# Rescheduling the last stages of a fused attention and mixture-of-experts kernel: earlier expert results, gate and SiLU, and the tail's PSUM copies moved to the vector engine

A Trainium2 kernel in raw Bass, reviewed for correctness before it was run.

## The reference

~~~python
import numpy as np
import jax
import jax.numpy as jnp
def _softmax(x, axis=-1):
    return jax.nn.softmax(x, axis=axis)
def _gelu(x):
    return jax.nn.gelu(x, approximate=True)
def _silu(x):
    return jax.nn.silu(x)
def _sigmoid(x):
    return jax.nn.sigmoid(x)
def _layernorm(x, axis=-1, eps=1e-05):
    m = jnp.mean(x, axis=axis, keepdims=True)
    v = jnp.var(x, axis=axis, keepdims=True)
    return (x - m) / jnp.sqrt(v + eps)
def _scatter_add(tgt, idx, src, axis=0):
    return tgt.at[idx].add(src)
def _segment_sum(src, seg, n):
    return jax.ops.segment_sum(src, seg, n)
kernel_name = 'mk_recurrent_d1_jaxref_r8_f9e0ab'
def setup_inputs(seed: int=0):
    np.random.seed(seed)
    _w = jnp.asarray
    def _L0_attn_setup():
        import jax, jax.numpy as jnp
        import numpy as np
        B, S, D, H = (2, 256, 128, 16)
        HD = D // H
        key = jax.random.key(seed)
        ks = jax.random.split(key, 5)
        x = jax.random.normal(ks[0], (B, S, D), dtype=jnp.float32)
        qk_w = jax.random.normal(ks[1], (D, 2 * D), dtype=jnp.float32) * 0.02
        qk_b = jnp.zeros((2 * D,), dtype=jnp.float32)
        v_w = jax.random.normal(ks[2], (D, D), dtype=jnp.float32) * 0.02
        cproj_w = jax.random.normal(ks[3], (D, D), dtype=jnp.float32) * 0.02
        resid_gain = jnp.ones((1, H, 1, 1), dtype=jnp.float32)
        skip_gain = jnp.ones((1, H, 1, 1), dtype=jnp.float32)
        centre_gain = jnp.ones((1, H, 1, 1), dtype=jnp.float32)
        return {'x': x, 'qk_w': qk_w, 'qk_b': qk_b, 'v_w': v_w, 'cproj_w': cproj_w, 'resid_gain': resid_gain, 'skip_gain': skip_gain, 'centre_gain': centre_gain}
    _L0_attn_in = _L0_attn_setup()
    def _L0_ffn_setup():
        import jax, jax.numpy as jnp
        import numpy as np
        CAPACITY_FACTOR = 1.25
        key = jax.random.key(seed)
        k1, k2, k3, k4 = jax.random.split(key, 4)
        B, S, D, E, H = (2, 256, 128, 16, 512)
        inputs = jax.random.normal(k1, (B, S, D), dtype=jnp.float32)
        gate_w = jax.random.normal(k2, (E, D), dtype=jnp.float32) / np.float32(np.sqrt(D))
        w1 = jax.random.normal(k3, (E, D, H), dtype=jnp.float32) / np.float32(np.sqrt(D))
        w2 = jax.random.normal(k4, (E, H, D), dtype=jnp.float32) / np.float32(np.sqrt(H))
        return {'inputs': inputs, 'gate_w': gate_w, 'w1': w1, 'w2': w2}
    _L0_ffn_in = _L0_ffn_setup()
    _d = {'L0_attn_x': _L0_attn_in['x'], 'L0_attn_qk_w': _L0_attn_in['qk_w'], 'L0_attn_qk_b': _L0_attn_in['qk_b'], 'L0_attn_v_w': _L0_attn_in['v_w'], 'L0_attn_cproj_w': _L0_attn_in['cproj_w'], 'L0_attn_resid_gain': _L0_attn_in['resid_gain'], 'L0_attn_skip_gain': _L0_attn_in['skip_gain'], 'L0_attn_centre_gain': _L0_attn_in['centre_gain'], 'L0_ffn_gate_w': _L0_ffn_in['gate_w'], 'L0_ffn_w1': _L0_ffn_in['w1'], 'L0_ffn_w2': _L0_ffn_in['w2']}
    _x0 = _d['L0_attn_x']
    _d['L0_attn_x'] = jax.random.normal(jax.random.fold_in(jax.random.key(seed), 1), (4, 512, 128), dtype=_x0.dtype)
    del _x0
    return _d
def reference(L0_attn_x, L0_attn_qk_w, L0_attn_qk_b, L0_attn_v_w, L0_attn_cproj_w, L0_attn_resid_gain, L0_attn_skip_gain, L0_attn_centre_gain, L0_ffn_gate_w, L0_ffn_w1, L0_ffn_w2):
    def _L0_attn_ref(x, qk_w, qk_b, v_w, cproj_w, resid_gain, skip_gain, centre_gain):
        import jax, jax.numpy as jnp
        import numpy as np
        B, S, D, H = (2, 256, 128, 16)
        HD = D // H
        b, s, d = x.shape
        h, hd = (H, d // H)
        qk = x @ qk_w + qk_b
        q, k = jnp.split(qk, 2, axis=-1)
        v = x @ v_w
        q = q.reshape(b, s, h, hd).transpose(0, 2, 1, 3)
        k = k.reshape(b, s, h, hd).transpose(0, 2, 1, 3)
        v = v.reshape(b, s, h, hd).transpose(0, 2, 1, 3)
        scores = jnp.einsum('bhqd,bhkd->bhqk', q, k) / jnp.sqrt(jnp.float32(hd))
        causal = jnp.tril(jnp.ones((s, s), dtype=bool))
        neg = jnp.finfo(scores.dtype).min
        scores = jnp.where(causal, scores, neg)
        attn = jax.nn.softmax(scores, axis=-1)
        row = jnp.arange(1, s + 1, dtype=jnp.float32)
        uniform = jnp.tril(jnp.ones((s, s), dtype=jnp.float32) / row[:, None])
        eye = jnp.eye(s, dtype=jnp.float32)
        new_attn = resid_gain * attn + skip_gain * eye[None, None] - centre_gain * uniform[None, None]
        out = jnp.einsum('bhqk,bhkd->bhqd', new_attn, v)
        out = out.transpose(0, 2, 1, 3).reshape(b, s, d)
        out = out @ cproj_w
        return out
    def _L0_ffn_ref(inputs, gate_w, w1, w2):
        import jax, jax.numpy as jnp
        import numpy as np
        CAPACITY_FACTOR = 1.25
        orig_shape = inputs.shape
        D = orig_shape[-1]
        tokens = inputs.reshape(-1, D)
        T = tokens.shape[0]
        E = gate_w.shape[0]
        C = int(CAPACITY_FACTOR * T / E)
        logits = tokens @ gate_w.T
        probs = jax.nn.softmax(logits, axis=-1)
        expert_idx = jnp.argmax(probs, axis=-1)
        mask = jax.nn.one_hot(expert_idx, E, dtype=jnp.int32)
        locations = jnp.cumsum(mask, axis=0) - 1
        mask = mask * (locations < C)
        loc_oh = jax.nn.one_hot(locations, C, dtype=probs.dtype)
        sec_mask = mask[:, :, None].astype(probs.dtype) * loc_oh
        combine_weights = probs[:, :, None] * sec_mask
        dispatch = jnp.einsum('tec,td->ecd', sec_mask, tokens)
        h = jax.nn.relu(jnp.einsum('ecd,edh->ech', dispatch, w1))
        expert_out = jnp.einsum('ech,ehd->ecd', h, w2)
        ans = jnp.einsum('tec,ecd->td', combine_weights, expert_out)
        return ans.reshape(orig_shape)
    x = L0_attn_x
    xn = _layernorm(x, axis=-1)
    s = _L0_attn_ref(xn, L0_attn_qk_w, L0_attn_qk_b, L0_attn_v_w, L0_attn_cproj_w, L0_attn_resid_gain, L0_attn_skip_gain, L0_attn_centre_gain)
    g = _silu(_L0_ffn_ref(xn, L0_ffn_gate_w, L0_ffn_w1, L0_ffn_w2))
    x = x + s * g
    return x
_drawn_inputs = setup_inputs
def setup_inputs(seed=0):
    import zlib
    import numpy as np
    out = dict(_drawn_inputs(seed))
    spreads = {'L0_attn_qk_b': (0.0, 0.8),
     'L0_attn_resid_gain': (1.0, 0.6),
     'L0_attn_skip_gain': (1.0, 0.6),
     'L0_attn_centre_gain': (1.0, 0.6)}
    factors = {'L0_attn_qk_w': 8.0,
     'L0_attn_v_w': 8.0,
     'L0_attn_cproj_w': 8.0,
     'L0_ffn_gate_w': 8.0,
     'L0_ffn_w1': 8.0,
     'L0_ffn_w2': 8.0}
    for name, (base, spread) in spreads.items():
        noise = np.random.default_rng([zlib.crc32(name.encode()), seed]).standard_normal(out[name].shape)
        drawn = base * np.exp(spread * noise) if base else spread * noise
        out[name] = jnp.asarray(drawn.astype(out[name].dtype))
    for name, factor in factors.items():
        out[name] = (out[name] * factor).astype(out[name].dtype)
    return out
~~~

## The kernel before

This version passed the check below.

Parts that the change does not touch are left out, as marked.

~~~python
from contextlib import ExitStack
import numpy as np
import concourse.bass as bass
from concourse import mybir
F32 = mybir.dt.float32
BF16 = mybir.dt.bfloat16
I32 = mybir.dt.int32
U32 = mybir.dt.uint32
ALU = mybir.AluOpType
ACT = mybir.ActivationFunctionType
AX = mybir.AxisListType
P = 128
NEG = -1.0e30
ONE_ONE = float(np.array([0x3F803F80], np.uint32).view(np.float32)[0])
DROPPED = 1.0e6
def attention_moe_block(nc, x, qk_w, qk_b, v_w, cproj_w, resid_gain, skip_gain, centre_gain, gate_w, w1, w2, out):
    B, S, D = x.shape
    H = resid_gain.shape[1]
    HD = D // H
    E, _, F = w1.shape
    T = B * S
    CAP = int(1.25 * T / E)
    NT = T // P
    QT = S // P
    G = 4
    NG = H // G
    FC = F // P
    SLOTS = E * CAP
    SB = SLOTS // P
    PAIRS = 6
    R = PAIRS * HD
    MR = R + 3
    S1N = 2 * G + G // 2 + 1
    S2N = 2 * G + G // 2
    VB = (NT + 2) // 3
    WR = 3
    PART_PAIRS = ((0, 0), (0, 1), (1, 0), (1, 1), (0, 2), (2, 0))
    SCALE = float(HD) ** -0.5
    assert D == P and S == 4 * P and HD == 8 and H == 16 and SLOTS % P == 0
    K = B * NG
    LAG = 2
    STAGES = range(-LAG, K)
    SILU_AT = 13
    tasks = {}
    def place(kind, arg, stage, step):
        tasks.setdefault((stage, step), []).append((kind, arg))
    V_AHEAD = VB
    for i in range(V_AHEAD, VB):
        place("v", i, -2, i + 1)
    place("prefix", 0, -2, 0)
    place("route_a", 0, -2, 2)
    place("route_b", 0, -2, 5)
    for t in range(NT):
        place("scatter", t, *divmod(-2 * S1N + 9 + t, S1N))
    place("qk", 1, 0, 3)
    place("qk_low", 1, 0, 4)
    place("place", 1, 0, 4)
    for b in range(2, B):
        place("qk", b, (b - 1) * NG - 1, 3)
        place("qk_low", b, (b - 1) * NG - 1, 4)
        place("place", b, (b - 1) * NG, 4)
    for k in range(K):
        place("maxT", k, k - 1, 1)
        place("max_low", k, k - 1, 2)
    for k in range(1, K):
        for kb, step in enumerate((0, 2, 4, 5)):
            place("weigh", (k - 1, kb), k, step)
        place("copy_o", k - 1, k, 6)
        place("oT", k - 1, k, 8)
    for b in range(B):
        place("cum", b, b * NG, 9)
    place("slots_load", 0, 1, 4)
    for i in range(SB // 4):
        place("slotT", i, 2, 5 + i)
    at = 3
    for stage, n in zip(range(3, 9), (3, 3, 3, 3, 2, 2)):
        for j in range(n):
            e = at - 3
            at += 1
            step = j * 8 // n
            place("hid", (e, 0), stage, step)
            place("hid", (e, 1), stage, step + 1)
            place("res", e, stage, step + 3)
    for i in range(SB // 4):
        place("resT", i, 9, 1 + i)
    place("clear", 0, 2, 9)
    for t in range(NT):
        place("gather", t, *divmod(10 * S1N + 11 * t // 8, S1N))
    for b in range(B):
        place("gate", b, 12, 2 * b + 1)
        if b:
            place("prefix", b, (b - 1) * NG + 1, 0)
    place("attT", 0, SILU_AT, ("late", 4))
    place("proj", 0, SILU_AT, ("late", 8))
    for b in range(1, B - 1):
        place("attT", b, K - 3 + b, 3)
        place("proj", b, K - 3 + b, 7)
    def stage_order(k):
        order, late = [], []
        for i in range(S1N):
            if k >= 0 and i < S2N:
                order.append(("s2", i))
            if k + LAG < K:
                (late if k == SILU_AT else order).append(("s1", i))
            order += tasks.get((k, i), ())
            late += tasks.get((k, ("late", i)), ())
        if k == SILU_AT:
            order.append(("silu", 0))
        return order + late
    orders = {k: stage_order(k) for k in STAGES}
    uses = ["columns", "xT0", "q0", "k0"] + [f"xT{b}" for b in range(1, B)] + [f"v{i}" for i in range(V_AHEAD)]
    for k in STAGES:
        for kind, arg in orders[k]:
            if kind == "qk":
                uses += [f"q{arg}", f"k{arg}"]
            elif kind == "hid":
                uses.append(f"hid{arg[0]}_{arg[1]}")
            elif kind == "route_b":
                uses.append("route")
            elif kind in ("v", "maxT", "slotT", "res", "resT", "oT", "cum", "attT", "proj"):
                uses.append(f"{kind}{arg}")
    uses += [f"oT{K - 1}", f"attT{B - 1}", f"proj{B - 1}"]
    use_of = {name: n for n, name in enumerate(uses)}
    with ExitStack() as ctx:
        def sb(name, shape, dt=F32):
            return ctx.enter_context(nc.sbuf_tensor(name, shape, dt))
        def sem(name):
            return ctx.enter_context(nc.semaphore(name))
        def dram(name, shape, dt):
            return nc.dram_tensor(name, shape, dt, kind="Internal").ap()
# ... lines 131 to 151 left out
        warm = sb("warm", [P, 1])
        oT_sb = sb("oT_sb", [P, 2, S])
        att_T = sb("att_T", [P, S])
        y_sb = rest
        wqk = sb("wqk", [P, 2, HD, H])
        wqk_raw = att_T[:, 0:2 * D]
        brow_raw = att_T[0:1, 2 * D:4 * D]
        wvg = sb("wvg", [P, D + E])
        wc = sb("wc", [P, D])
# ... lines 161 to 190 left out
        def bank(name):
            return ctx.enter_context(nc.psum_tensor(name, [P, 512], F32))
# ... lines 193 to 243 left out
        masked = sem("masked")
        weighed = sem("weighed")
        o_copied = sem("o_copied")
        nm_hi_ready = sem("nm_hi_ready")
        nm_mid_ready = sem("nm_mid_ready")
# ... lines 249 to 259 left out
        def take(name):
            n = use_of[name]
            if n >= 2:
                nc.tensor.wait_ge(mi_free[n % 2], n // 2)
            return mi_bank[n % 2]
        def full(name):
            return mi_full[use_of[name] % 2]
        def free(name):
            return mi_free[use_of[name] % 2]
        def wait_full(eng, name):
            eng.wait_ge(full(name), use_of[name] // 2 + 1)
            return mi_bank[use_of[name] % 2]
        def wait_free(eng, name):
            eng.wait_ge(free(name), use_of[name] // 2 + 1)
        def wait_x_turned(eng, b):
            wait_free(eng, f"xT{b}")
        def placed_dmas(b):
            return PAIRS + (1 if b >= 2 else 0)
        def query_blocks(g, i):
            if i < 2 * G:
                return [(g * G + i % G, QT - 1 - i // G)]
            if i < S1N - 1:
                return [(g * G + 2 * (i - 2 * G) + j, 1) for j in range(2)]
            return [(g * G + j, 0) for j in range(G)]
        def split_lo(eng, engine, b):
            for i in range(2):
                eng.wait_ge(mid_ready, 2 * b + i + 1)
                engine.tensor_tensor(parts[:, i, 2, :], rest[:, i, :], parts[:, i, 1, :], ALU.subtract)\
                    .then_inc(lo_ready, 1)
        block = ctx.enter_context(nc.Block())
        @block.sync
        def _(sp):
            for b in range(B):
                sp.dma_start(x_sb[:, b * QT:(b + 1) * QT, :], x[b].rearrange("(t p) d -> p t d", p=P))\
                    .then_inc(x_loaded[b], 16)
            sp.dma_start(wvg[:, 0:D], v_w).then_inc(wv_loaded, 16)
            sp.dma_start(wc[:, :], cproj_w).then_inc(wc_loaded, 16)
            for i, gain in enumerate((resid_gain, skip_gain, centre_gain)):
                sp.dma_start(gains[:, i, :], gain.rearrange("a h b c -> (a b c) h").to_broadcast([P, H]))\
                    .then_inc(gains_loaded, 16)
            by_part = parts[:, :, :, :].rearrange("p i c t -> p (i c) t")
            def place_parts(b):
                par = b % 2
                if b >= 2:
                    sp.wait_ge(s2_full, (b - 1) * NG * S2N)
                    sp.dma_start(qs[R:MR, par], qs[64:64 + MR - R, par]).then_inc(parts_placed[b], 16)
                else:
                    sp.wait_ge(q_filled[b], 1)
                    sp.wait_ge(k_filled, b + 1)
                for row, (cq, ck) in enumerate(PART_PAIRS):
                    if row == 0:
                        sp.wait_ge(hi_ready, 2 * b + 2)
# ... lines 312 to 322 left out
            def place_max(k):
                sp.wait_ge(nm_lo_ready, k + 1)
                b, g = divmod(k, NG)
                sp.dma_start(max_rows[k].rearrange("c h (t q) -> (h t) c q", q=P), negm[:, k % 2]).then_inc(max_stored[k % 2], 16)
                sp.wait_ge(max_stored[k % 2], 16 * (k // 2 + 1))
# ... lines 328 to 337 left out
            for k in STAGES:
                for kind, arg in orders[k]:
# ... lines 340 to 343 left out
                    elif kind == "slots_load":
                        sp.wait_ge(scattered, 16 * NT)
                        sp.dma_start(slot_sb[:, :, :], slot_rows.rearrange("(k p) d -> p k d", p=P))\
                            .then_inc(slots_loaded, 16)
                    elif kind == "res" and arg + WR < E:
                        load_expert(arg + WR)
                    elif kind == "resT" and arg == SB // 4 - 1:
                        for i in range(SB // 4):
                            wait_free(sp, f"resT{i}")
                        sp.dma_start(result_rows.rearrange("(k p) d -> p k d", p=P), slot_sb[:, :, :])\
                            .then_inc(results_stored, 16)
# ... lines 355 to 360 left out
        def _(pool):
# ... lines 362 to 385 left out
            def scatter(t):
# ... lines 387 to 389 left out
                pool.indirect_dma_start(
                    slot_rows, bass.IndirectOffsetOnAxis(ap=idx[:, t:t + 1].bitcast(U32), axis=0),
                    xn[:, t, :], None, bounds_check=SLOTS - 1, oob_is_err=False).then_inc(scattered, 16)
            def gather(t):
                if t == 0:
                    pool.wait_ge(fg_cleared, 1)
# ... lines 396 to 418 left out
            def mask_probs(k, bank):
                blocks = probs[:, k % 2, :, :].rearrange("p u (c q) -> p (u c) q", q=P)
                for n, first, apart in ((G, 0, QT), (2 * G, G * QT, QT), (2 * G, G * QT + 3, QT), (S2N, 2 * G * QT, 2)):
                    if n == bank + 1:
                        pool.wait_ge(s2_free, k * S2N + n)
                        v = blocks[:, first:first + apart * (G - 1) + 1:apart, :]
                        nc.gpsimd.affine_select(out=v, in_=v, compare_op=ALU.is_ge, fill=0.0, base=0,
                                                pattern=[[0, G], [1, P]], channel_multiplier=-1).then_inc(masked, 1)
            def gate(b):
                pool.wait_ge(gathered[b], 16 * QT)
                if b == 0:
# ... lines 430 to 433 left out
            for k in STAGES:
                for kind, arg in orders[k]:
# ... lines 436 to 446 left out
                    elif kind == "gather":
                        gather(arg)
                    elif kind == "gate":
                        gate(arg)
        @block.scalar
        def _(act):
            act.dma_start(wqk_raw, qk_w).then_inc(wqk_loaded, 16)
            act.dma_start(gate_sb[:, :], gate_w).then_inc(small_loaded, 16)
            act.dma_start(brow_raw, qk_b.rearrange("(o n) -> o n", o=1)).then_inc(small_loaded, 16)
            act.wait_ge(const_step, 4)
            nc.scalar.activation(warm[:, :], onesf[:, 0:1], ACT.Sqrt)
            act.wait_ge(small_loaded, 32)
            nc.scalar.activation(brow[:, :, :, :], brow_raw.rearrange("o (i h d) -> o i d h", i=2, h=H), ACT.Copy)\
                .then_inc(brow_turned, 1)
            act.wait_ge(wqk_loaded, 16)
            nc.scalar.activation(wqk[:, :, :, :], wqk_raw.rearrange("p (i h d) -> p i d h", i=2, h=H), ACT.Copy)\
                .then_inc(wqk_turned, 1)
            def deviation(turn):
                act.wait_ge(var_ready, turn + 1)
                ts = slice(turn * QT, NT if turn else QT)
                nc.scalar.activation(rstd[:, 1, ts], rstd[:, 0, ts], ACT.Sqrt).then_inc(std_ready, 1)
            def copy_xT(b):
                m = wait_full(act, f"xT{b}")
                nc.scalar.activation(xnT[b], m[:, :], ACT.Copy).then_inc(free(f"xT{b}"), 1)
            def split_hi(b):
                if b:
                    act.wait_ge(parts_placed[b - 1], 16 * placed_dmas(b - 1))
                else:
                    wait_free(act, "columns")
                for i, n in enumerate("qk"):
                    m = wait_full(act, f"{n}{b}")
                    nc.scalar.activation(parts[:, i, 0, :], m[:, :], ACT.Identity,
                                         bias=bias[:, i:i + 1]).then_inc(hi_ready, 1)
            def split_mid(b):
                for i, n in enumerate("qk"):
                    wait_free(act, f"{n}{b}")
                    nc.scalar.activation(parts[:, i, 1, :], rest[:, i, :], ACT.Copy).then_inc(mid_ready, 1)
            deviation(0)
            m = wait_full(act, "columns")
            nc.scalar.activation(wvg[:, D:D + E], m[:, 0:E], ACT.Copy).then_inc(wvg_ready, 1)
            nc.scalar.activation(bias[:, :], m[:, E:E + 2], ACT.Copy).then_inc(free("columns"), 1)
            copy_xT(0)
            deviation(1)
            split_hi(0)
            split_mid(0)
            for b in range(1, B):
                copy_xT(b)
            act.wait_ge(ones_filled, 1)
            def copy_values(i):
                m = wait_full(act, f"v{i}")
                n = min(3, NT - 3 * i)
                vg = m[:, 0:n * (D + E)].rearrange("p (t c) -> p t c", t=n)
                nc.scalar.activation(v_aug[:, 3 * i:3 * i + n, :, 0:HD],
                                     vg[:, :, 0:D].rearrange("p t (h d) -> p t h d", h=H), ACT.Copy).then_inc(v_ready, 1)
                nc.scalar.activation(lg[:, 3 * i:3 * i + n, :], vg[:, :, D:D + E], ACT.Copy).then_inc(free(f"v{i}"), 1)
            for i in range(V_AHEAD):
                copy_values(i)
            def exponential(k, i):
                n = k * S2N + i
                if i == 0 and k >= 2:
                    act.wait_ge(weighed, k - 1)
                act.wait_ge(s2_full, n + 1)
                nc.scalar.activation(probs[:, k % 2, i, :], s2_bank[n % 3][:, :], ACT.Exp,
                                     scale=SCALE).then_inc(s2_free, 1)
            def copy_o(k):
                act.wait_ge(weighed, k + 1)
                if k >= 2:
                    wait_full(act, f"oT{k - 2}")
                nc.scalar.activation(oT_sb[:, k % 2, :], o_bank[:, :], ACT.Copy).then_inc(o_copied, 1)
            def copy_attT(b):
                m = wait_full(act, f"attT{b}")
                nc.scalar.activation(att_T[:, :], m[:, :], ACT.Copy).then_inc(free(f"attT{b}"), 1)
            def part(k, kind, arg):
                if kind == "s2":
                    exponential(k, arg)
                elif kind == "v":
                    copy_values(arg)
                elif kind == "route_a":
                    act.wait_ge(gate_shift_ready, 1)
                    nc.scalar.activation(rt[:, 1], rt[:, 0], ACT.Exp).then_inc(gate_exp_ready, 1)
                elif kind == "qk":
                    split_hi(arg)
                elif kind == "qk_low":
                    split_mid(arg)
                elif kind == "slotT":
                    m = wait_full(act, f"slotT{arg}")
                    nc.scalar.activation(slot_xT[:, arg * 4 * P:(arg + 1) * 4 * P], m[:, :], ACT.Copy)\
                        .then_inc(free(f"slotT{arg}"), 1)
                elif kind == "hid":
                    e, c = arg
                    m = wait_full(act, f"hid{e}_{c}")
                    nc.scalar.activation(hid[:, e % 2, 2 * c:2 * c + 2, :],
                                         m[:, 0:2 * CAP].rearrange("p (c s) -> p c s", c=2), ACT.Relu)\
                        .then_inc(free(f"hid{e}_{c}"), 1)
                elif kind == "copy_o":
                    copy_o(arg)
                elif kind == "maxT":
                    m = wait_full(act, f"maxT{arg}")
                    if arg >= 2:
                        act.wait_ge(max_stored[arg % 2], 16 * (arg // 2))
                    nc.scalar.activation(negm[:, arg % 2, 0, :], m[0:G * QT, 0:P], ACT.Copy, scale=-1.0)\
                        .then_inc(nm_hi_ready, 1)
                elif kind == "max_low":
                    wait_free(act, f"maxT{arg}")
                    nc.scalar.activation(negm[:, arg % 2, 1, :], mrest[:, :], ACT.Copy).then_inc(nm_mid_ready, 1)
                elif kind == "silu":
                    for b in range(B):
                        act.wait_ge(gated, b + 1)
                        nc.scalar.activation(fg[:, b * QT:(b + 1) * QT, :], fg[:, b * QT:(b + 1) * QT, :], ACT.Silu)\
                            .then_inc(silu_ready, 1)
                elif kind == "attT":
                    copy_attT(arg)
            for k in STAGES:
                for kind, arg in orders[k]:
                    part(k, kind, arg)
            copy_o(K - 1)
            copy_attT(B - 1)
        @block.tensor
        def _(pe):
            pe.wait_ge(consts_ready, 1)
            pe.wait_ge(small_loaded, 32)
            m = take("columns")
            nc.tensor.transpose(m[:, 0:E], gate_sb[:, :], identf[0:E, 0:E])
            pe.wait_ge(brow_turned, 1)
            for i in range(2):
                col = brow[:, i].rearrange("o d h -> o (d h)")
                mm = nc.tensor.matmul(m[:, E + i:E + i + 1], col, identf[0:1, 0:1], start=True, stop=True,
                                      skip_group_check=True)
            mm.then_inc(full("columns"), 1)
            def turn_x(b):
                pe.wait_ge(xn_ready[b], 1)
                m = take(f"xT{b}")
                for t in range(QT):
                    mm = nc.tensor.transpose(m[:, t * P:(t + 1) * P], xn[:, b * QT + t, :], identf[:, :])
                mm.then_inc(full(f"xT{b}"), 1)
            def project_qk(b):
                for i, n in enumerate("qk"):
                    m = take(f"{n}{b}")
                    wait_x_turned(pe, b)
# ... lines 586 to 620 left out
            def scores_by_query(k, i):
                b, g = divmod(k, NG)
                n = k * S1N + i
                if i == 0 and g == 0:
                    pe.wait_ge(parts_placed[b], 16 * placed_dmas(b))
                if n >= 2:
# ... lines 627 to 629 left out
                w = (blocks[0][1] + 1) * P
                for j, (h, qt) in enumerate(blocks):
                    nc.tensor.matmul(pt[:, j * w:(j + 1) * w], qs[:, b % 2, h, qt * P:(qt + 1) * P],
                                     ks[:, b % 2, h, 0:w], start=(j == 0), stop=False, skip_group_check=True)
# ... lines 634 to 638 left out
            def scores_by_key(k, i):
                b, g = divmod(k, NG)
                n = k * S2N + i
                if i == 0:
# ... lines 643 to 649 left out
                elif i < 2 * G:
                    blocks = [(h0 + i - G, 1, 0), (h0 + i - G, 3, 3 * P)]
                else:
                    blocks = [(h0 + 2 * (i - 2 * G), 2, 0), (h0 + 2 * (i - 2 * G) + 1, 2, 2 * P)]
                for h, kb, at in blocks:
                    w = S - kb * P
                    mm = nc.tensor.matmul(pt[:, at:at + w], ks[:, b % 2, h, kb * P:(kb + 1) * P],
                                          qs[:, b % 2, h, kb * P:S], start=True, stop=True, skip_group_check=True)
                mm.then_inc(s2_full, 1)
            def probs_of(par, j, kb):
                if kb == 0:
                    return probs[:, par, j, :]
                if kb == 1:
                    return probs[:, par, G + j, 0:3 * P]
                if kb == 3:
                    return probs[:, par, G + j, 3 * P:4 * P]
                return probs[:, par, 2 * G + j // 2, (j % 2) * 2 * P:(j % 2 + 1) * 2 * P]
            def weigh_values(k, kb):
                b, g = divmod(k, NG)
                pe.wait_ge(s2_free, k * S2N + (G, 2 * G, S2N, 2 * G)[kb])
                pe.wait_ge(masked, 4 * k + (1, 2, 4, 3)[kb])
                if kb == 0:
                    if k == 0:
                        pe.wait_ge(o_filled, 1)
                    else:
                        pe.wait_ge(o_copied, k)
                for j in range(G):
                    mm = nc.tensor.matmul(o_bank[32 * j:32 * j + HD + 1, kb * P:S], v_aug[:, b * QT + kb, g * G + j, :],
                                          probs_of(k % 2, j, kb), start=(kb == 0), stop=(kb == QT - 1),
                                          skip_group_check=True)
                if kb == QT - 1:
                    mm.then_inc(weighed, 1)
            def turn_o(k):
                m = take(f"oT{k}")
                pe.wait_ge(o_copied, k + 1)
                for t in range(QT):
                    mm = nc.tensor.transpose(m[:, t * P:(t + 1) * P], oT_sb[:, k % 2, t * P:(t + 1) * P], identf[:, :])
                mm.then_inc(full(f"oT{k}"), 1)
            def sum_values(b):
                m = take(f"cum{b}")
                pe.wait_ge(vpre_ready, 2 * b + 2)
                va = v_aug[:, b * QT:(b + 1) * QT, :, 0:HD].rearrange("p t h d -> p (t h) d")
                nc.tensor.matmul(m[:, :], upto[:, :], va, start=True, stop=False, skip_group_check=True)
                nc.tensor.matmul(m[:, P:2 * P], onesf[:, :], va[:, 0:H, :], start=False, stop=False,
                                 skip_group_check=True)
                nc.tensor.matmul(m[:, 2 * P:4 * P], onesf[:, :], v_pre[:, :, :].rearrange("p t d -> p (t d)"),
                                 start=False, stop=True, skip_group_check=True).then_inc(full(f"cum{b}"), 1)
            def turn_max(k):
                m = take(f"maxT{k}")
                pe.wait_ge(s1_free, (k + 1) * S1N)
                nc.tensor.transpose(m[0:G * QT, 0:P], mx[:, k % 2].rearrange("p h t -> p (h t)"), identf[:, :])\
                    .then_inc(full(f"maxT{k}"), 1)
# ... lines 702 to 727 left out
            def turn_attn(b):
                m = take(f"attT{b}")
                pe.wait_ge(attn_ready, (b + 1) * NG)
                for t in range(QT):
                    mm = nc.tensor.transpose(m[:, t * P:(t + 1) * P], attn[:, b * QT + t, :], identf[:, :])
                mm.then_inc(full(f"attT{b}"), 1)
            def project_attn(b):
                m = take(f"proj{b}")
                wait_free(pe, f"attT{b}")
                if b == 0:
                    pe.wait_ge(wc_loaded, 16)
                for t in range(QT):
                    mm = nc.tensor.matmul(m[:, t * P:(t + 1) * P], att_T[:, t * P:(t + 1) * P], wc[:, :],
                                          start=True, stop=True, skip_group_check=True)
                mm.then_inc(full(f"proj{b}"), 1)
            def part(k, kind, arg):
                if kind == "s2":
                    scores_by_key(k, arg)
                elif kind == "s1":
                    scores_by_query(k + LAG, arg)
                elif kind == "v":
                    project_v(arg)
                elif kind == "route_b":
                    count_ahead()
                elif kind == "weigh":
                    weigh_values(*arg)
                elif kind == "qk":
                    project_qk(arg)
# ... lines 756 to 760 left out
                elif kind == "res":
                    expert_result(arg)
                elif kind == "resT":
                    if arg == 0:
                        for e in (E - 2, E - 1):
                            wait_free(pe, f"res{e}")
                    turn_blocks(f"resT{arg}", lambda s: slot_xT[:, s * P:(s + 1) * P], 4 * arg)
                elif kind == "oT":
                    turn_o(arg)
                elif kind == "cum":
                    sum_values(arg)
                elif kind == "maxT":
                    turn_max(arg)
                elif kind == "attT":
                    turn_attn(arg)
                elif kind == "proj":
                    project_attn(arg)
            for k in STAGES:
                for kind, arg in orders[k]:
                    part(k, kind, arg)
            for kb in range(QT):
                weigh_values(K - 1, kb)
            turn_o(K - 1)
            turn_attn(B - 1)
            project_attn(B - 1)
        @block.vector
        def _(dve):
            ln = [0]
            def ln_count(ins):
                ln[0] += 1
                ins.then_inc(ln_step, 1)
                return ln[0]
            def deviations(batches):
                tiles = range(batches[0] * QT, (batches[-1] + 1) * QT)
                ts = slice(tiles[0], tiles[-1] + 1)
                for t in tiles:
                    if t % QT == 0:
                        dve.wait_ge(x_loaded[t // QT], 16)
                    n = ln_count(nc.vector.bn_stats(stats[:, t, :], x_sb[:, t, :]))
                first = n - len(tiles) + 1
                for j, t in enumerate(tiles):
                    dve.wait_ge(ln_step, first + j)
                    n = ln_count(nc.vector.bn_aggr(mv[:, t, :], stats[:, t, :]))
                dve.wait_ge(ln_step, n)
                turn = 0 if batches[0] == 0 else 1
                nc.vector.tensor_scalar(rstd[:, 0, ts], mv[:, ts, 1], 1e-5, None, ALU.add).then_inc(var_ready, 1)
                dve.wait_ge(std_ready, turn + 1)
# ... lines 808 to 816 left out
            def split_rest(b):
                for i, n in enumerate("qk"):
                    m = wait_full(dve, f"{n}{b}")
                    dve.wait_ge(hi_ready, 2 * b + i + 1)
                    nc.vector.scalar_tensor_tensor(out=rest[:, i, :], in0=m[:, :], scalar=bias[:, i:i + 1],
                                                   in1=parts[:, i, 0, :], op0=ALU.add, op1=ALU.subtract)\
                        .then_inc(free(f"{n}{b}"), 1)
            def normalise_x(b):
                dve.wait_ge(rstd_ready, 2 if b else 1)
                for t in range(b * QT, (b + 1) * QT):
                    ins = nc.vector.tensor_scalar(xn[:, t, :], x_sb[:, t, :], mv[:, t, 0:1], rstd[:, 0, t:t + 1],
# ... lines 828 to 835 left out
            for b in range(2, B):
                normalise_x(b)
            nc.vector.memset(o_bank[:, :], 0.0).then_inc(o_filled, 1)
            steps = [0]
            def step(ins):
                steps[0] += 1
                ins.then_inc(route_step, 1)
                dve.wait_ge(route_step, steps[0])
            def by_token(v):
                return v.rearrange("p (t o) -> p t o", o=1).to_broadcast([P, NT, E])
            def by_expert(v):
                return v.rearrange("p (o e) -> p o e", o=1).to_broadcast([P, NT, E])
# ... lines 848 to 861 left out
            def number_slots():
# ... lines 863 to 867 left out
                nc.vector.tensor_tensor(rt[:, 2], m[:, 0:NT * E].rearrange("p (t e) -> p t e", e=E), onehot[:, :, :],
                                        ALU.mult).then_inc(free("route"), 1)
                wait_free(dve, "route")
                step(nc.vector.tensor_reduce(rtc[:, 5, :], rt[:, 2], AX.X, ALU.add))
# ... lines 872 to 894 left out
            def normalise(k):
                b, g = divmod(k, NG)
                m = wait_full(dve, f"oT{k}")
                ov = m[:, :].rearrange("p (t j r) -> p t j r", t=QT, j=G)
                nc.vector.reciprocal(rec[:, :, :], ov[:, :, :, HD]).then_inc(norm_step, 1)
# ... lines 900 to 903 left out
                weight = recg[:, :, :].rearrange("p t (j o) -> p t j o", o=1).to_broadcast([P, QT, G, HD])
                nc.vector.tensor_tensor(onorm[:, :, :, :], ov[:, :, :, 0:HD], weight, ALU.mult).then_inc(free(f"oT{k}"), 1)
                wait_free(dve, f"oT{k}")
                if g == 0:
                    dve.wait_ge(base_ready, b + 1)
                av = attn[:, b * QT:(b + 1) * QT, g * G * HD:(g + 1) * G * HD].rearrange("p t (j d) -> p t j d", j=G)
                nc.vector.tensor_tensor(av, av, onorm[:, :, :, :], ALU.add).then_inc(attn_ready, 1)
            def take_off_means(b):
# ... lines 912 to 915 left out
                nc.vector.tensor_tensor(cum_part[:, :, :, :].rearrange("p t h d -> p (t h) d"),
                                        m[:, :].rearrange("p (n d) -> p n d", d=HD), gain, ALU.mult)\
                    .then_inc(free(f"cum{b}"), 1)
                wait_free(dve, f"cum{b}")
                dve.wait_ge(skip_ready, b + 1)
# ... lines 921 to 923 left out
            def finish(b):
                m = wait_full(dve, f"proj{b}")
                dve.wait_ge(silu_ready, b + 1)
                if b >= 2:
                    dve.wait_ge(y_stored[b % 2], 16 * (b // 2))
                fv = fg[:, b * QT:(b + 1) * QT, :].rearrange("p t d -> p (t d)")
                nc.vector.tensor_tensor(y_sb[:, b % 2, :], m[:, :], fv, ALU.mult).then_inc(free(f"proj{b}"), 1)
                wait_free(dve, f"proj{b}")
                xv = x_sb[:, b * QT:(b + 1) * QT, :].rearrange("p t d -> p (t d)")
                nc.vector.tensor_tensor(y_sb[:, b % 2, :], y_sb[:, b % 2, :], xv, ALU.add).then_inc(y_ready, 1)
            def part(k, kind, arg):
                if kind == "s1":
                    row_maxima(k + LAG, arg)
                elif kind == "route_a":
                    choose_experts()
# ... lines 939 to 942 left out
                elif kind == "res":
                    m = wait_full(dve, f"res{arg}")
                    nc.vector.tensor_copy(slot_xT[:, arg * CAP:(arg + 1) * CAP], m[:, 0:CAP]).then_inc(free(f"res{arg}"), 1)
                elif kind == "resT":
                    m = wait_full(dve, f"resT{arg}")
                    nc.vector.tensor_copy(slot_sb[:, 4 * arg:4 * arg + 4, :].rearrange("p k d -> p (k d)"), m[:, :])\
                        .then_inc(free(f"resT{arg}"), 1)
                elif kind == "oT":
                    normalise(arg)
                elif kind == "cum":
                    take_off_means(arg)
                elif kind == "maxT":
                    m = wait_full(dve, f"maxT{arg}")
                    dve.wait_ge(nm_hi_ready, arg + 1)
                    nc.vector.scalar_tensor_tensor(out=mrest[:, :], in0=m[0:G * QT, 0:P], scalar=-1.0,
                                                   in1=negm[:, arg % 2, 0, :], op0=ALU.mult, op1=ALU.subtract)\
                        .then_inc(free(f"maxT{arg}"), 1)
                elif kind == "max_low":
                    dve.wait_ge(nm_mid_ready, arg + 1)
                    nc.vector.tensor_tensor(negm[:, arg % 2, 2, :], mrest[:, :], negm[:, arg % 2, 1, :], ALU.subtract)\
                        .then_inc(nm_lo_ready, 1)
                elif kind == "proj":
                    finish(arg)
            for k in STAGES:
                for kind, arg in orders[k]:
                    part(k, kind, arg)
            normalise(K - 1)
            finish(B - 1)
_INS = ["L0_attn_x", "L0_attn_qk_w", "L0_attn_qk_b", "L0_attn_v_w", "L0_attn_cproj_w", "L0_attn_resid_gain",
        "L0_attn_skip_gain", "L0_attn_centre_gain", "L0_ffn_gate_w", "L0_ffn_w1", "L0_ffn_w2"]
def kernel(**inputs):
    import numpy as _np
    import concourse.bacc as _bacc
    from concourse import mybir as _mybir
    from concourse.bass_utils import run_bass_kernel_spmd as _run
    nc = _bacc.Bacc("TRN2", target_bir_lowering=False, num_devices=1)
    arrays, args = {}, []
    for name in _INS:
        a = _np.ascontiguousarray(inputs[name])
        arrays[f"in_{name}"] = a
        args.append(nc.dram_tensor(f"in_{name}", a.shape, _mybir.dt.from_np(a.dtype), kind="ExternalInput").ap())
    shape = inputs["L0_attn_x"].shape
    args.append(nc.dram_tensor("out_0", shape, _mybir.dt.float32, kind="ExternalOutput").ap())
    attention_moe_block(nc, *args)
    r = _run(nc, [arrays], core_ids=[0])
    return r.results[0]["out_0"]
~~~

## The change

The change shortens the kernel's tail. Expert results, the gather, the gate and the SiLU all move about one stage earlier, so batches 1 and 2 can be projected and stored sooner. In the last two stages the vector engine has no row maxima left to compute, so it takes over the copies of `o_bank` and `attT` from the scalar engine, which is still busy with exponentials. The last group's value products move into the final stage, with key block 3 before key block 2 because its probabilities are ready first.

~~~diff
--- before.py
+++ after.py
@@ -39,9 +39,9 @@
     assert D == P and S == 4 * P and HD == 8 and H == 16 and SLOTS % P == 0
     K = B * NG
     LAG = 2
     STAGES = range(-LAG, K)
-    SILU_AT = 13
+    SILU_AT = 12
     tasks = {}
     def place(kind, arg, stage, step):
         tasks.setdefault((stage, step), []).append((kind, arg))
     V_AHEAD = VB
@@ -62,40 +62,44 @@
     for k in range(K):
         place("maxT", k, k - 1, 1)
         place("max_low", k, k - 1, 2)
     for k in range(1, K):
-        for kb, step in enumerate((0, 2, 4, 5)):
+        last = k == K - 1
+        for kb, step in enumerate((0, 1, 2, 3) if last else (0, 2, 4, 5)):
             place("weigh", (k - 1, kb), k, step)
-        place("copy_o", k - 1, k, 6)
-        place("oT", k - 1, k, 8)
+        place("copy_o", k - 1, k, 4 if last else 6)
+        place("oT", k - 1, k, 5 if last else 8)
+    for kb, step in ((0, 7), (1, S1N - 1), (3, S1N - 1), (2, S1N - 1)):
+        place("weigh", (K - 1, kb), K - 1, step)
+    place("copy_o", K - 1, K - 1, S1N - 1)
     for b in range(B):
         place("cum", b, b * NG, 9)
     place("slots_load", 0, 1, 4)
     for i in range(SB // 4):
         place("slotT", i, 2, 5 + i)
     at = 3
-    for stage, n in zip(range(3, 9), (3, 3, 3, 3, 2, 2)):
+    for stage, n in zip(range(3, 9), (3, 3, 3, 3, 3, 1)):
         for j in range(n):
             e = at - 3
             at += 1
             step = j * 8 // n
             place("hid", (e, 0), stage, step)
             place("hid", (e, 1), stage, step + 1)
             place("res", e, stage, step + 3)
     for i in range(SB // 4):
-        place("resT", i, 9, 1 + i)
+        place("resT", i, 8, 5 + i)
     place("clear", 0, 2, 9)
     for t in range(NT):
-        place("gather", t, *divmod(10 * S1N + 11 * t // 8, S1N))
+        place("gather", t, *divmod(9 * S1N + 2 + 11 * t // 8, S1N))
     for b in range(B):
-        place("gate", b, 12, 2 * b + 1)
+        place("gate", b, 11, 2 * b + 3)
         if b:
             place("prefix", b, (b - 1) * NG + 1, 0)
     place("attT", 0, SILU_AT, ("late", 4))
     place("proj", 0, SILU_AT, ("late", 8))
     for b in range(1, B - 1):
-        place("attT", b, K - 3 + b, 3)
-        place("proj", b, K - 3 + b, 7)
+        place("attT", b, SILU_AT + b, 3)
+        place("proj", b, SILU_AT + b, 7)
     def stage_order(k):
         order, late = [], []
         for i in range(S1N):
             if k >= 0 and i < S2N:
@@ -280,8 +284,20 @@
                 return [(g * G + i % G, QT - 1 - i // G)]
             if i < S1N - 1:
                 return [(g * G + 2 * (i - 2 * G) + j, 1) for j in range(2)]
             return [(g * G + j, 0) for j in range(G)]
+        def copy_out(eng, out, src):
+            if eng is nc.vector:
+                return nc.vector.tensor_copy(out, src)
+            return nc.scalar.activation(out, src, ACT.Copy)
+        def copy_o(eng, k):
+            eng.wait_ge(weighed, k + 1)
+            if k >= 2:
+                wait_full(eng, f"oT{k - 2}")
+            copy_out(eng, oT_sb[:, k % 2, :], o_bank[:, :]).then_inc(o_copied, 1)
+        def copy_attT(eng, b):
+            m = wait_full(eng, f"attT{b}")
+            copy_out(eng, att_T[:, :], m[:, :]).then_inc(free(f"attT{b}"), 1)
         def split_lo(eng, engine, b):
             for i in range(2):
                 eng.wait_ge(mid_ready, 2 * b + i + 1)
                 engine.tensor_tensor(parts[:, i, 2, :], rest[:, i, :], parts[:, i, 1, :], ALU.subtract)\
@@ -507,16 +523,8 @@
                     act.wait_ge(weighed, k - 1)
                 act.wait_ge(s2_full, n + 1)
                 nc.scalar.activation(probs[:, k % 2, i, :], s2_bank[n % 3][:, :], ACT.Exp,
                                      scale=SCALE).then_inc(s2_free, 1)
-            def copy_o(k):
-                act.wait_ge(weighed, k + 1)
-                if k >= 2:
-                    wait_full(act, f"oT{k - 2}")
-                nc.scalar.activation(oT_sb[:, k % 2, :], o_bank[:, :], ACT.Copy).then_inc(o_copied, 1)
-            def copy_attT(b):
-                m = wait_full(act, f"attT{b}")
-                nc.scalar.activation(att_T[:, :], m[:, :], ACT.Copy).then_inc(free(f"attT{b}"), 1)
             def part(k, kind, arg):
                 if kind == "s2":
                     exponential(k, arg)
                 elif kind == "v":
@@ -537,10 +545,10 @@
                     m = wait_full(act, f"hid{e}_{c}")
                     nc.scalar.activation(hid[:, e % 2, 2 * c:2 * c + 2, :],
                                          m[:, 0:2 * CAP].rearrange("p (c s) -> p c s", c=2), ACT.Relu)\
                         .then_inc(free(f"hid{e}_{c}"), 1)
-                elif kind == "copy_o":
-                    copy_o(arg)
+                elif kind == "copy_o" and k + LAG < K:
+                    copy_o(act, arg)
                 elif kind == "maxT":
                     m = wait_full(act, f"maxT{arg}")
                     if arg >= 2:
                         act.wait_ge(max_stored[arg % 2], 16 * (arg // 2))
@@ -553,15 +561,13 @@
                     for b in range(B):
                         act.wait_ge(gated, b + 1)
                         nc.scalar.activation(fg[:, b * QT:(b + 1) * QT, :], fg[:, b * QT:(b + 1) * QT, :], ACT.Silu)\
                             .then_inc(silu_ready, 1)
-                elif kind == "attT":
-                    copy_attT(arg)
+                elif kind == "attT" and k + LAG < K:
+                    copy_attT(act, arg)
             for k in STAGES:
                 for kind, arg in orders[k]:
                     part(k, kind, arg)
-            copy_o(K - 1)
-            copy_attT(B - 1)
         @block.tensor
         def _(pe):
             pe.wait_ge(consts_ready, 1)
             pe.wait_ge(small_loaded, 32)
@@ -665,8 +671,9 @@
                     return probs[:, par, G + j, 3 * P:4 * P]
                 return probs[:, par, 2 * G + j // 2, (j % 2) * 2 * P:(j % 2 + 1) * 2 * P]
             def weigh_values(k, kb):
                 b, g = divmod(k, NG)
+                final = QT - 2 if k == K - 1 else QT - 1
                 pe.wait_ge(s2_free, k * S2N + (G, 2 * G, S2N, 2 * G)[kb])
                 pe.wait_ge(masked, 4 * k + (1, 2, 4, 3)[kb])
                 if kb == 0:
                     if k == 0:
@@ -674,11 +681,11 @@
                     else:
                         pe.wait_ge(o_copied, k)
                 for j in range(G):
                     mm = nc.tensor.matmul(o_bank[32 * j:32 * j + HD + 1, kb * P:S], v_aug[:, b * QT + kb, g * G + j, :],
-                                          probs_of(k % 2, j, kb), start=(kb == 0), stop=(kb == QT - 1),
+                                          probs_of(k % 2, j, kb), start=(kb == 0), stop=(kb == final),
                                           skip_group_check=True)
-                if kb == QT - 1:
+                if kb == final:
                     mm.then_inc(weighed, 1)
             def turn_o(k):
                 m = take(f"oT{k}")
                 pe.wait_ge(o_copied, k + 1)
@@ -777,10 +784,8 @@
                     project_attn(arg)
             for k in STAGES:
                 for kind, arg in orders[k]:
                     part(k, kind, arg)
-            for kb in range(QT):
-                weigh_values(K - 1, kb)
             turn_o(K - 1)
             turn_attn(B - 1)
             project_attn(B - 1)
         @block.vector
@@ -962,12 +967,17 @@
                     nc.vector.tensor_tensor(negm[:, arg % 2, 2, :], mrest[:, :], negm[:, arg % 2, 1, :], ALU.subtract)\
                         .then_inc(nm_lo_ready, 1)
                 elif kind == "proj":
                     finish(arg)
+                elif kind == "copy_o" and k + LAG >= K:
+                    copy_o(dve, arg)
+                elif kind == "attT" and k + LAG >= K:
+                    copy_attT(dve, arg)
             for k in STAGES:
                 for kind, arg in orders[k]:
                     part(k, kind, arg)
             normalise(K - 1)
+            copy_attT(dve, B - 1)
             finish(B - 1)
 _INS = ["L0_attn_x", "L0_attn_qk_w", "L0_attn_qk_b", "L0_attn_v_w", "L0_attn_cproj_w", "L0_attn_resid_gain",
         "L0_attn_skip_gain", "L0_attn_centre_gain", "L0_ffn_gate_w", "L0_ffn_w1", "L0_ffn_w2"]
 def kernel(**inputs):
~~~

## The check

The check is the build for the chip, then a run in the instruction-level simulator with its race detector on. The run must end, and the outputs must be finite and agree with the reference within bounds. The ways it can end:

A. it passes
B. a data race: two accesses to the same memory (SBUF, PSUM or DRAM) that nothing orders, a PSUM bank conflict among them
C. a semaphore race: a wait that different increments can meet, or an increment or clear that is not ordered with a wait and can change what the wait sees
D. deadlock or hang: instructions wait on each other for ever, whether the build finds the cycle, the simulator stops, or the run times out
E. NaN or inf turns up in an output or on the way
F. wrong values: finite, but they differ from the reference by more than the check allows
G. a read of memory that was never written or still holds another tile's data, or an access out of bounds
H. the build refuses the kernel: no space, an operand or instruction that the hardware rules do not allow, or a check of the builder such as low-precision accumulation
I. the chip stops the program with an error

## The review, before the run

The numbers are B=4, NG=4, K=16, S1N=11, S2N=10, NT=16, E=16 and SB=20. Every engine walks the same `orders`, so a deadlock needs an item that waits on something later in the list.

**Last group, `weigh_values(15, kb)`.**
- Block 0 sits at (15,7), after s2 items 0–7. It needs `s2_free` ≥ 154, `masked` ≥ 61 and `o_copied` ≥ 15. `copy_o(14)` is at (15,4).
- Blocks 1, 3, 2 sit at step 10, when all ten s2 items are issued. They need `s2_free` 158, 158, 160 and `masked` 62, 63, 64, which matches Pool's mask order.
- `final` is 2 only for k=15, so `weighed` rises once, after the true last product.
- `start=(kb == 0)` still clears each quadrant first and covers all 512 columns. By the Trainium skill's PSUM page, later products without the flag add where bits are set, so swapping blocks 2 and 3 only reorders a sum.

**`o_copied` with two incrementing engines.** ACT makes increments 1–13 and DVE makes 14–16. DVE's first waits for `weighed` ≥ 14. PE reaches that only after `pe.wait_ge(o_copied, k)` with k=13. The increments are totally ordered, so no wait is ambiguous.

**`oT_sb`.** DVE's write for k=13 reuses ACT's half from k=11. `wait_full(eng, f"oT{k - 2}")` orders it after PE's reads, and PE's `o_copied` wait orders those after ACT's write.

**`o_bank`.** DVE reads after `weighed`, and PE overwrites only after `o_copied`. The bank is never read while being written.

**`att_T`.** ACT writes batches 0 and 1 (stages 12, 13). DVE writes batch 2 at (14,3) and batch 3 at the end. `finish(b-1)` on DVE has already waited for `proj{b-1}`, so PE's reads of the old contents are over. The ACT-to-DVE write order runs through `wait_free(pe, f"attT{b}")`.

**Two-bank ring.** `uses` is rebuilt from `orders`. It ends oT14, oT15, attT3, proj3, as PE takes them. Take oT15 needs oT13 free, attT3 needs oT14, and proj3 needs oT15. DVE's tail is `normalise(15)`, `copy_attT(dve, 3)`, `finish(3)`, which closes without a cycle. ACT and DVE split copies on complementary tests of `k + LAG`, so none is lost or doubled.

**Experts.**
- 3·5+1 = 16 experts are placed. In a three-expert stage the starts are steps 0, 2, 5 and the results 3, 5, 8, so `hid[e % 2]` is reused only after its reader.
- Stage 7 with `qk3` at step 3 repeats the pattern stage 3 already had.
- res15 is at (8,3) and resT0 at (8,5), guarded by waits on res14 and res15.
- The SP store is at (8,9). Gathers run from (9,2) to (11,0), gates from (11,3) to (11,9), and SiLU ends stage 12's main part. All are in dependency order.

**Late s1 at stage 12.** It now holds group 14, and maxT14 is at (13,1). Group 15 is computed in stage 13, and maxT15 is at (14,1).

**`y_sb = rest`.** The last `rest` use belongs to `qk3`/`qk_low3` in stage 7. The first `y_sb` write is in stage 12, after `silu_ready`, which follows ACT's and Pool's earlier work.

**`probs`.** `exponential` keeps its own `weighed` ≥ k−1 wait, so removing ACT's `copy_o` loses no ordering.

**Operands and numerics.** The fp32 PSUM-to-SBUF `tensor_copy` is allowed on VectorE. `o_bank` was zeroed first, so unused partitions are defined.

**Least trusted place:** `if eng is nc.vector`. If the block passed an object other than `nc.vector`, DVE's copies would be emitted as `nc.scalar.activation` while their waits stayed on DVE. The kernel calls `act.dma_start` and `pool.indirect_dma_start` on the block arguments, which suggests they are the engine objects themselves. The library code that would prove it is not shown.

A 0.78, B 0.07, C 0.03, D 0.04, E 0.005, F 0.025, G 0.01, H 0.035, I 0.005.
Forecast: A.

## The result

The version passed the check.

## Which parts matter

Each of these was run through the same check:

- the change without its part at lines 43 to 69 (from `SILU_AT = 13`) of the kernel before: deadlocked ("DeadlockException: Deadlock detected! / simulate(): machine quiescent with 18 timeline(s) still parked — deadlock: /   core 0 I-231: parked on SemWait { wait: SyncWait { sync_type: semaphore, id: 180, ant_name: Some("y_ready"), wait_mode: sem_ge_imm, wait_value: Some(4), wait_reg: None }, receive_overhead_ns: 0 }")
- the change without its part at lines 669 to 680 (from `pe.wait_ge(s2_free, k * S2N + (G, 2 * G, S2N, 2 * G)[kb])`) of the kernel before: failed with a data race ("PsumBankConflict: PSUM bank conflict (core 0): PE WRITE(o_bank) and the earlier DVE READ(o_bank) both use PSUM bank 5, partitions 0-31, and nothing orders them: the earlier instruction is DVE instruction #396 and engine PE is only synchronized with DVE instructions through #391. Two engines may not access one 2048-byte PSUM bank within the same 32-partition quadrant at the same time, reads included and whether or not their bytes overlap (here partitions 0-127 on DVE and 0-8 on PE): the bank is one single-ported RAM per partition and the hardware does not")

## Why

**When `weighed` rises.** This is the riskiest place. For k=15 the key blocks are issued 0, then 1, 3, 2, so block 3 is no longer last. `final = QT - 2 if k == K - 1 else QT - 1` moves the single increment to block 2. DVE's `copy_o` waits `eng.wait_ge(weighed, k + 1)`, so its read of `o_bank` follows the last product.

The run without lines 669 to 680 shows the slip. `weighed` then rises at block 3, the copy may start, and PE still writes block 2. The tool reports "PE WRITE(o_bank) and the earlier DVE READ(o_bank)" on bank 5. Its "0-8 on PE" matches `o_bank[32 * j:32 * j + HD + 1, ...]` for j=0. Its "0-127 on DVE" matches the copy of `o_bank[:, :]`. Only k=15 has a block after block 3.

**The tail that moved into the schedule.** The PE loop over `weigh_values(K - 1, kb)` and ACT's `copy_o(K - 1)` are gone from the tails. Their replacements are the new `place("weigh", (K - 1, kb), ...)` and `place("copy_o", K - 1, K - 1, S1N - 1)`.

The run without lines 43 to 69 drops those placements. On PE, `turn_o(K - 1)` follows the stage loop and waits for `o_copied` ≥ 16. On DVE, `copy_o(dve, 15)` would stand inside the loop, before `normalise(K - 1)`; it is now absent. The sixteenth increment therefore never comes. `normalise(15)` waits for oT15, `finish(3)` stands after it, and `y_ready` stops at 3. The printed message is a waiter for `y_ready` = 4, which fits.

**Two engines on `o_copied`.** ACT copies groups 0 to 12 and DVE copies 13 to 15, by the complementary tests `k + LAG < K` and `k + LAG >= K`. DVE's first copy needs `weighed` ≥ 14. PE raises that only after waiting for `o_copied` ≥ 13, so the increments form one order. Dropping ACT's test would copy some groups twice and spoil the counts (not run).

**`oT_sb` halves.** DVE's copy of group 13 overwrites ACT's group 11. The chain is ACT's `o_copied`, PE's `turn_o(11)`, then `full("oT11")`. On DVE the wait inside `copy_o` is already met, because `normalise(11)` stands earlier and made it.

**`att_T`.** ACT writes batches 0 and 1, DVE writes 2 and 3. DVE passes `finish(b - 1)` before writing batch b, so PE has read the old contents. In DVE's tail, `copy_attT(dve, B - 1)` must follow `normalise(K - 1)`. `turn_attn(3)` waits for `attn_ready` 16, so the opposite order would deadlock (not run).

**The sum.** `start=(kb == 0)` covers all 512 columns before any other block. The Trainium skill's page "PSUM — Partial Sum Buffer" says a matmul without that flag adds where the bit is set. Swapping blocks 2 and 3 therefore changes only the order of addition.

**Not settled.** The first run removed several edits together, so it does not test `SILU_AT = 12` alone or the faster steps for group 14. The moves of experts, `resT`, gather and gate were not run separately; the reading and the pass support them. No run shows a speed gain.

## On a chip

The simulator pass leaves the run time on a chip open; nothing shown measures it. The Trainium skill's page "ScalarE: Activation LUTs" measures `Exp` off by up to 165 ULP for inputs in [1,2), and this kernel depends on `Exp` for its softmax and its routing probabilities.

## The review in hindsight

The forecast was right. The deciding step was "`final` is 2 only for k=15, so `weighed` rises once, after the true last product." The run without that part failed at exactly this point, with a PSUM bank conflict on `o_bank`.

The place given the least trust, `if eng is nc.vector`, turned out sound, and the second run settles it. The message names a DVE read of `o_bank` over partitions 0-127. In the printed code only `copy_out` through `nc.vector.tensor_copy` gives that read. The test therefore holds inside the block, and DVE does its own copies.

One statement was too narrow: "a deadlock needs an item that waits on something later in the list." An item missing from the list whose increment is waited for hangs the kernel as well. The first run does this: the tail calls are removed and the placements that replace them are absent. The review's counts, "DVE makes 14–16" and "none is lost or doubled", covered the case for this version, so the conclusion did not suffer.

## What to carry to other kernels

When pieces of an accumulation are reordered, find the semaphore increment tied to "the last piece" and move it with the order. Otherwise the consumer can read the PSUM bank while a matmul still writes it.

When calls move from a tail into a schedule table, check removal and placement as a pair, and count increments up to the largest value waited for. A missing call whose increment is waited for can show up as a deadlock, and the reported waiter may stand several steps downstream of it.
